# A change to a kernel

A Trainium2 kernel in raw Bass. Each change is traced through the code before it is run; then its result is given, and at the end why.

## The inputs

From the reference program:

~~~python
kernel_name = 'mk_adj_resnorm_d2_adj_r2_a782b7'
_drawn_inputs = setup_inputs
def setup_inputs(seed: int=0):
    np.random.seed(seed)
    _w = jnp.asarray
    def _rec_inputs():
        import jax
        import jax.numpy as jnp
        _gk = jax.random.key(seed)
        x = -0.0002928 + 1 * jax.random.normal(jax.random.fold_in(_gk, 1), (2048, 512), jnp.float32)
        _a = jax.random.bernoulli(jax.random.fold_in(_gk, 2), 0.00390625, (2048, 2048))
        _af = _a.astype(jnp.float32)
        adj = _af
        return (x, adj)
    x, adj = _rec_inputs()
    def _L0_gnn_setup():
        import jax, jax.numpy as jnp
        import numpy as np
        N = 2048
        D_IN = 512
        H = 16
        DH = D_IN // H
        ALPHA = 0.2
        MASK_VAL = -65500.0
        key = jax.random.key(seed)
        ks = jax.random.split(key, 7)
        x = jax.random.normal(ks[0], (N, D_IN), dtype=jnp.float32)
        adj = jax.random.randint(ks[1], (N, N), 0, 2).astype(jnp.float32)
        s = 1.0 / np.sqrt(D_IN)
        W_seq = jax.random.normal(ks[2], (D_IN, D_IN), dtype=jnp.float32) * s
        a1 = jax.random.normal(ks[3], (DH,), dtype=jnp.float32) / np.sqrt(DH)
        a2 = jax.random.normal(ks[4], (DH,), dtype=jnp.float32) / np.sqrt(DH)
        W_out = jax.random.normal(ks[5], (D_IN, D_IN), dtype=jnp.float32) * s
        b_out = jax.random.normal(ks[6], (D_IN,), dtype=jnp.float32) * 0.01
        return {'x': x, 'adj': adj, 'W_seq': W_seq, 'a1': a1, 'a2': a2, 'W_out': W_out, 'b_out': b_out}
    _L0_gnn_all = _L0_gnn_setup()
    _L0_gnn_in = {k: v for k, v in _L0_gnn_all.items() if k in ('W_seq', 'a1', 'a2', 'W_out', 'b_out')}
    del _L0_gnn_all
    def _L1_gnn_setup():
        import jax, jax.numpy as jnp
        import numpy as np
        N = 4096
        D = 512
        def adjacent_mat(adj):
            adj = adj + jnp.eye(adj.shape[0], dtype=adj.dtype)
            deg = jnp.sum(adj, axis=1)
            dinv = jnp.where(deg > 0, deg ** (-0.5), 0.0).astype(adj.dtype)
            return dinv[:, None] * adj * dinv[None, :]
        key = jax.random.key(seed)
        k1, k2 = jax.random.split(key)
        x = jax.random.normal(k1, (N, D), dtype=jnp.float32)
        Coefficient2 = 1e-08 * jnp.ones((N, N), dtype=jnp.float32)
        A = jax.random.uniform(k2, (N, N), dtype=jnp.float32)
        return {'x': x, 'Coefficient2': Coefficient2, 'A': A}
    _L1_gnn_all = _L1_gnn_setup()
    _L1_gnn_in = {k: v for k, v in _L1_gnn_all.items() if k in ()}
    del _L1_gnn_all
    return {'x': x, 'adj': adj, 'L0_gnn_W_seq': _L0_gnn_in['W_seq'], 'L0_gnn_a1': _L0_gnn_in['a1'], 'L0_gnn_a2': _L0_gnn_in['a2'], 'L0_gnn_W_out': _L0_gnn_in['W_out'], 'L0_gnn_b_out': _L0_gnn_in['b_out']}
def setup_inputs(seed=0):
    import zlib
    import numpy as np
    out = dict(_drawn_inputs(seed))
    spreads = {}
    factors = {}
    for name, (base, spread) in spreads.items():
        noise = np.random.default_rng([zlib.crc32(name.encode()), seed]).standard_normal(out[name].shape)
        drawn = base * np.exp(spread * noise) if base else spread * noise
        out[name] = jnp.asarray(drawn.astype(out[name].dtype))
    for name, factor in factors.items():
        out[name] = (out[name] * factor).astype(out[name].dtype)
    return out
~~~

## The kernel

This version passes the check below. Parts that the changes do not touch are left out, as marked.

~~~python
import concourse.bass as bass
from concourse import mybir
from contextlib import ExitStack
N, D, H = 2048, 512, 16
P = 128
NB = N // P
KB = D // P
# ... lines 8 to 36 stand in the diff
OWN_AT = [0, 2]
CUT_AT = [4, 5, 6, 7, 9]
AHEAD = 3
QCUTS = [0, 4, 8, 12, 14, NB]
Q = len(QCUTS) - 1
EARLY = KB - 1
# ... lines 43 to 47 left out
XCUTS = [0, 1, 2, 4, 8, 12, NB]
# ... lines 49 to 68 left out
def build(nc, x, x_turned, adj, w_seq, a1, a2, w_out, b_out, out):
    ctx = ExitStack()
    with ctx:
        def sb(name, shape, dt):
            return ctx.enter_context(nc.sbuf_tensor(name, shape, dt))
        def sem(name):
            return ctx.enter_context(nc.semaphore(name))
        K = 1024
        NST = 4
        adjT = sb("adjT", [P, NB, N], u8)
        S8 = sb("S8", [P, NB, N], u8)
        big = sb("big", [P, 64 * K], u8)
# ... lines 81 to 104 stand in the diff
        degp = sb("degp", [P, NB, 4], fp32)
        deg = sb("deg", [P, NB], fp32)
        dinv = sb("dinv", [P, NB], fp32)
        stats = sb("stats", [P, 2, 6], fp32)
        mv = sb("mv", [P, 4, 2], fp32)
        rstd = sb("rstd", [P, 4], fp32)
        G8 = big[:, 0:32 * K].rearrange("p (b n) -> p b n", b=NB)
        stage = big[:, 32 * K:64 * K].bitcast(fp32).rearrange("p (s n) -> p s n", s=NST)
        spare = vals[:, 1, :, :].rearrange("p b c -> p (b c)")
# ... lines 114 to 116 left out
        xT = seq[:, :, :, :].rearrange("p b h c -> p b (h c)")[:, :, 0:D].rearrange("p b (k i) -> p b k i", k=KB)
        W = rows[:, 1, :].rearrange("p (k n) -> p k n", k=KB)
# ... lines 119 to 121 left out
        masks = big[:, :].rearrange("p (s b n) -> p s b n", s=2, b=NB)
        z16 = big[:, 0:32 * K].bitcast(fp16).rearrange("p (b s n) -> p b s n", b=NB, s=2)
        r16 = big[:, 32 * K:64 * K].bitcast(fp16).rearrange("p (b s n) -> p b s n", b=NB, s=2)
        WO = big[:, 32 * K:40 * K].bitcast(fp32).rearrange("p (k n) -> p k n", k=KB)
# ... lines 126 to 130 left out
        vf = vals[:, :, :, :].rearrange("p s b c -> p (s b c)")[:, 0:6 * K].bitcast(fp32)
# ... lines 132 to 134 left out
        hid = seq[:, :, :, :].rearrange("p b h c -> p b (h c)")[:, :, 0:D]
        x1 = hid
        s_steps, s_rest = s_schedule()
# ... lines 138 to 144 stand in the diff
        bias_in = sem("bias_in")
        x_in = [sem(f"x_in{k}") for k in range(len(XCUTS) - 1)]
        adj_in = [sem(f"adj_in{k}") for k in range(NST)]
        consts = sem("consts")
# ... lines 149 to 164 left out
        s_ok = sem("s_ok")
# ... lines 166 to 168 left out
        prep = sem("prep")
# ... lines 170 to 174 left out
        e_in = sem("e_in")
        e_ok = sem("e_ok")
        scal_ok = sem("scal_ok")
        rows_in = [sem(f"rows_in{k}") for k in range(2)]
        act_masked = sem("act_masked")
# ... lines 180 to 192 stand in the diff
        deg_r = sem("deg_r")
        deg_ok = sem("deg_ok")
        wo_in = sem("wo_in")
# ... lines 196 to 220 left out
        block = ctx.enter_context(nc.Block())
# ... lines 222 to 224 left out
        def times_a(engine, s, done):
            engine.tensor_tensor(wtmp[:, s, :, :].rearrange("p k (h d) -> p (k h) d", d=DH),
                                 W.rearrange("p k (h d) -> p (k h) d", d=DH),
                                 a12[:, s, :].unsqueeze(1).broadcast_to((P, KB * H, DH)),
                                 ALU.mult).then_inc(done, 1)
# ... lines 230 to 232 left out
        def _(sp):
            def load_x(q):
                b0, b1 = XCUTS[q], XCUTS[q + 1]
                sp.dma_start(xT[:, b0:b1, :, :].rearrange("p b k i -> p b (k i)"), x_turned[:, b0:b1, :])\
# ... lines 237 to 240 left out
            sp.dma_start(a12[:, 0, :], a1.rearrange("(o d) -> o d", o=1).broadcast_to((P, DH))).then_inc(a12_in, 16)
            sp.dma_start(a12[:, 1, :], a2.rearrange("(o d) -> o d", o=1).broadcast_to((P, DH))).then_inc(a12_in, 16)
            for q in range(1, len(XCUTS) - 1):
                load_x(q)
            for b in range(NB):
# ... lines 246 to 249 left out
                if b == ROWS_OUT:
# ... lines 251 to 254 left out
                    sp.dma_start(rows[:, 0, :], a_dram[0:1, :].broadcast_to((P, N))).then_inc(rows_in[0], 16)
            sp.wait_ge(seq_mm, NB)
            sp.dma_start(rows[:, 1, :], a_dram[1:2, :].broadcast_to((P, N))).then_inc(rows_in[1], 16)
            with sp.Fori(0, (H - 2) // 2) as hp:
                for k in range(2):
                    h = hp * 2 + k
                    sp.wait_ge(masked, hp * (2 * NB) + NB * (k + 1))
                    sp.dma_start(rows[:, k, :], a_dram[bass.ds(h + 2, 1), :].broadcast_to((P, N)))\
                      .then_inc(rows_in[k], 16)
            sp.wait_ge(group_done, NG * H)
            sp.dma_start(WO, w_out.rearrange("(k p) n -> p k n", p=P)).then_inc(wo_in, 16)
            sp.dma_start(bias, b_out.rearrange("(o d) -> o d", o=1).broadcast_to((P, D))).then_inc(bias_in, 16)
            sp.wait_ge(group_done, NG * (H + 1))
# ... lines 268 to 273 left out
                sp.dma_start(out_v[b], o_sb[:, b % 2, :]).then_inc(out_done[b % 2], 16)
            for k in range(2):
                sp.wait_ge(out_done[k], 16 * NB // 2)
# ... lines 277 to 285 stand in the diff
            pool.affine_select(out=ident[:, :], in_=ident[:, :], compare_op=ALU.not_equal, fill=1.0,
                               base=0, pattern=[[-1, P]], channel_multiplier=1).then_inc(consts, 1)
            for k in range(KB):
# ... lines 289 to 291 left out
            def fill(b):
                pool.wait_ge(emp, b + 1)
                pool.wait_ge(adj_in[b % NST], 16 * (b // NST + 1))
                if b >= 2:
                    pool.wait_ge(adj_turned, 4 * (b - 1))
                pool.tensor_scalar(adjm[:, b % 2, :], stage[:, b % NST, :], empty[:, b:b + 1], ONE8,
# ... lines 298 to 361 stand in the diff
                    .then_inc(less1, 1)
            less_one(0)
            less_one(1)
            for n in range(2 * NB):
# ... lines 366 to 369 left out
                pool.tensor_scalar(rstd[:, s:s + 1], mv[:, s, 1:2], 1.0, EPS, ALU.mult, ALU.add).then_inc(var_ok, 1)
                pool.wait_ge(var_ok, n + 1)
                pool.tensor_tensor(rstd[:, s:s + 1], rstd[:, s:s + 1], chalf[:, 0:1], ALU.pow).then_inc(rstd_ok, 1)
        @block.scalar
        def _(act):
            def halve(b):
                act.wait_ge(adj_in[b % NST], 16 * (b // NST + 1))
                act.activation(G8[:, b, :].bitcast(fp8), stage[:, b % NST, :], ACT.Copy, scale=0.5,
                               accum_out=rsum[:, b:b + 1], saturate=False).then_inc(g_ok, 1)
            def adjt_out(b, c):
                act.wait_ge(adj_turned, 4 * b + c + 1)
                act.activation(adjT[:, 4 * c:4 * c + 4, b * P:(b + 1) * P].bitcast(fp8),
                               pb[2 + c][:, :].rearrange("p (j n) -> p j n", j=4),
                               ACT.Copy, saturate=False).then_inc(adjT_act, 1)
            def seq_out(b):
                act.wait_ge(seq_mm, b + 1)
                act.activation(seq[:, b, :, 0:DH], pb[b % 2][:, :].rearrange("p (h d) -> p h d", h=H),
                               ACT.Copy).then_inc(seq_ok, 1)
            for c in range(4):
                act.wait_ge(abrow_mm, c + 1)
                act.activation(abrow[:, c * CH:(c + 1) * CH], pb[4 + c][0:2 * H, :], ACT.Copy).then_inc(abrow_ok, 1)
                if c < AHEAD:
                    halve(c)
            for b in range(FIRST):
                seq_out(b)
# ... lines 395 to 413 stand in the diff
                            adjt_out(r, c)
                        if kind == "adj" and c == 2 and r + AHEAD < NB:
                            halve(r + AHEAD)
                seq_out(b)
                if b >= len(TURNED) - 1:
                    if compared == 0:
                        act.wait_ge(adjm_ok, NB)
                        act.wait_ge(adj_turned, 4 * NB)
                        act.wait_ge(rows_in[0], 16)
                    for _ in range((COMPS0 + [0] * NB)[b - len(TURNED) + 1]):
                        compare(1, compared, 0)
                        compared += 1
# ... lines 426 to 445 stand in the diff
                    act.wait_ge(o_mm, b - 1)
                act.activation(hT[:, b % 2, k0:k1, :],
                               pb[b % 2][:, k0 * P:k1 * P].rearrange("p (k n) -> p k n", k=k1 - k0),
                               ACT.Copy).then_inc(hT_ok, 1)
            def expo(b):
# ... lines 451 to 453 left out
                act.activation(t2[:, b % 2, :], t1[:, b % 4, :], ACT.Exp).then_inc(ex_ok, 1)
            def z_high(b):
                act.wait_ge(x1_ok, b + 1)
                act.activation(z16[:, b, 0, :], x1[:, b, :], ACT.Copy, scale=dinv[:, b:b + 1]).then_inc(z_hi_ok, 1)
            def lowpart(n, dst):
                act.wait_ge(lo32_ok, n + 1)
                act.activation(dst, t3[:, n % 2, :], ACT.Copy, scale=LOW).then_inc(part_ok, 1)
            for b in range(2):
                turn(b, b + 1, 0, EARLY)
            for b in range(2):
                turn(b, b + 3, EARLY, KB)
# ... lines 465 to 473 left out
            def lowsum(n):
# ... lines 475 to 477 left out
                act.activation(t2[:, n % 2, :], pb[bank_of(n) + 1][:, :], ACT.Copy, scale=1.0 / LOW)\
# ... lines 479 to 485 left out
        def _(dve):
# ... lines 487 to 490 left out
            for s, product in ((1, wmul), (0, wmul1)):
                dve.wait_ge(product, 1)
# ... lines 493 to 501 stand in the diff
                dve.scalar_tensor_tensor(G8[:, b, b * P:(b + 1) * P].bitcast(fp8), ident[:, :], 0.5,
                                         G8[:, b, b * P:(b + 1) * P].bitcast(fp8),
                                         ALU.mult, ALU.add, saturate=False).then_inc(g_done, 1)
            for b in range(AHEAD - 1):
                halved(b)
            def maximum():
                ab_v = pb[7][:, :].rearrange("p (b s h) -> p b s h", s=2, h=H)
                dve.wait_ge(ab_mm, 1)
                dve.tensor_copy(up[:, :, :], ab_v[:, :, 0, :]).then_inc(ab_ok, 1)
# ... lines 511 to 514 left out
                dve.tensor_scalar(negb[:, :, :], bcol[:, :, :], -1.0, None, ALU.mult).then_inc(prep, 1)
            def top_of():
                dve.wait_ge(top_turned, 1)
                dve.tensor_reduce(top[:, 0:1], pb[6][0:H, 0:P], axis=AX.X, op=ALU.max).then_inc(top_ok, 1)
                dve.wait_ge(top_ok, 1)
                dve.tensor_scalar(top[:, 1:1 + H], ident[0:H, 0:H], top[:, 0:1], None, ALU.mult).then_inc(top_ok, 1)
            def less_max():
                dve.wait_ge(top_mm, 1)
                dve.tensor_copy(bmax[:, :], pb[6][:, P:P + H]).then_inc(bmax_ok, 1)
                dve.wait_ge(bmax_ok, 1)
# ... lines 525 to 533 stand in the diff
                                pb[2 + c][:, :].rearrange("p (j n) -> p j n", j=4),
                                saturate=False).then_inc(adjT_dve, 1)
            def s_out(n, r, c, bank):
                dve.wait_ge(s_turned, n + 1)
                dve.scalar_tensor_tensor(S8[:, r, c * CH:(c + 1) * CH].bitcast(fp8), bank[:, :], 1.0,
                                         G8[:, r, c * CH:(c + 1) * CH].bitcast(fp8), ALU.mult, ALU.add,
                                         accum_out=degp[:, r, c:c + 1], saturate=False).then_inc(s_ok, 1)
            def own_compare(slot, t, h):
                dve.tensor_scalar(masks[:, slot, t, :], rows[:, 1 - slot, :], negb[:, t, bass.ds(h, 1)],
                                  ONE8, ALU.is_gt, ALU.mult).then_inc(dve_cmp, 1)
            def cut(slot, t):
                m = masks[:, slot, t, :].bitcast(u32)
                dve.tensor_tensor(m, m, adjT[:, t, :].bitcast(u32), ALU.bitwise_and).then_inc(masked, 1)
            n = own = cuts = 0
            for b in range(FIRST, NB):
                if b == MAX_AT:
                    maximum()
                if b == LESS_AT:
# ... lines 552 to 558 stand in the diff
                for k, small in enumerate(beside(b, todo)):
                    for kind, r, c in small:
                        if kind == "s":
                            s_out(n, r, c, pb[s_bank(n)])
                            n += 1
                        elif c % 2:
# ... lines 565 to 570 left out
                    if quarter == 0:
                        dve.wait_ge(rows_in[0], 16)
# ... lines 573 to 575 left out
                    if quarter in OWN_AT:
                        own_compare(1, NACT0 + own, 0)
                        own += 1
                    if quarter in CUT_AT:
                        dve.wait_ge(act_masked, cuts + 1)
# ... lines 581 to 593 stand in the diff
                    own_compare(slot, nact + s, h)
                dve.wait_ge(act_masked, acts + (s + 1))
                cut(slot, s)
# ... lines 597 to 609 stand in the diff
                dve.wait_ge(act_masked, t + 1)
                cut(1, t)
# ... lines 612 to 651 stand in the diff
            def stat(n, src):
                dve.wait_ge(mv_ok, n)
# ... lines 654 to 658 left out
            def elu(b):
# ... lines 660 to 662 left out
                dve.scalar_tensor_tensor(e, e, 1.0, xres[:, b % 2, :], ALU.min, ALU.add).then_inc(elu_ok, 1)
                dve.wait_ge(elu_ok, b + 1)
                dve.scalar_tensor_tensor(t, t, 0.0, e, ALU.max, ALU.add).then_inc(res_ok, 1)
                dve.wait_ge(res_ok, b + 1)
                stat(b, t)
            def left_over(n, src, scal, high):
                if n >= 2:
                    dve.wait_ge(part_ok, n - 1)
                dve.scalar_tensor_tensor(t3[:, n % 2, :], src, scal, high, ALU.mult, ALU.subtract)\
                   .then_inc(lo32_ok, 1)
            def norm(b):
                dve.wait_ge(rstd_ok, b + 1)
                dve.tensor_scalar(x1[:, b, :], t1[:, b % 4, :], mv[:, b % 4, 0:1], rstd[:, b % 4:b % 4 + 1],
                                  ALU.subtract, ALU.mult).then_inc(x1_ok, 1)
# ... lines 677 to 681 left out
            dve.wait_ge(prep, 4)
# ... lines 683 to 697 left out
            for b in range(NB):
                total(b)
                dve.tensor_scalar(r16[:, b, 0, :], t1[:, b % 4, :], dinv[:, b:b + 1], None, ALU.mult).then_inc(hi_ok, 1)
                dve.wait_ge(hi_ok, b + 1)
                left_over(NB + b, t1[:, b % 4, :], dinv[:, b:b + 1], r16[:, b, 0, :])
            def scale_out(b):
# ... lines 704 to 707 left out
                dve.tensor_scalar(o_sb[:, b % 2, :], t1[:, n % 4, :], mv[:, n % 4, 0:1],
                                  rstd[:, n % 4:n % 4 + 1], ALU.subtract, ALU.mult).then_inc(o_ok, 1)
            for b in range(NB):
                n = NB + b
                t, part = t1[:, n % 4, :], t2[:, n % 2, :]
# ... lines 713 to 725 left out
        def _(pe):
            i8m = ident8[:, :]
            pe.sem_inc(group_done, NG)
            def project(b, k):
# ... lines 730 to 735 left out
                last = pe.matmul(pb[b % 2][:, :], xT[:, b, k, :], W[:, k, :], start=(k == 0), stop=(k == KB - 1))
                if k == KB - 1:
                    last.then_inc(seq_mm, 1)
            def turn_adj(b, c):
# ... lines 740 to 743 left out
                for j in range(4):
                    jb = 4 * c + j
                    last = pe.matmul(pb[2 + c][:, j * P:(j + 1) * P],
                                     adjm[:, b % 2, jb * P:(jb + 1) * P].bitcast(fp8), i8m,
                                     start=(j == 0), stop=(j == 3), skip_group_check=True)
                last.then_inc(adj_turned, 1)
            def turn_s(n, r, c):
                bank, k = pb[s_bank(n)], n - s_first
# ... lines 752 to 754 left out
                if k in (4, 5):
                    pe.wait_ge(s_ok, s_first)
                elif k >= 6:
                    pe.wait_ge(s_ok, n - 5)
                elif k < 0 and n >= 2:
                    pe.wait_ge(s_ok, n - 1)
                for j in range(4):
                    last = pe.matmul(bank[:, j * P:(j + 1) * P],
                                     G8[:, 4 * c + j, r * P:(r + 1) * P].bitcast(fp8), i8m,
                                     start=(j == 0), stop=(j == 3), skip_group_check=True)
                last.then_inc(s_turned, 1)
# ... lines 766 to 769 left out
            for c in range(4):
                for b in range(4 * c, 4 * c + 4):
                    if b >= FIRST and b in XCUTS:
                        pe.wait_ge(x_in[XCUTS.index(b)], 16)
                for k in range(KB):
# ... lines 775 to 781 stand in the diff
                    pe.wait_ge(abrow_ok, 2)
                if b == TURN_AT:
                    pe.wait_ge(abrow_ok, 4)
                    for j in range(NB):
                        last = pe.matmul(pb[7][:, j * 2 * H:(j + 1) * 2 * H], abrow[:, j * P:(j + 1) * P],
                                         ident[0:2 * H, 0:2 * H], start=True, stop=True)
                    last.then_inc(ab_mm, 1)
# ... lines 789 to 795 left out
                for k in range(KB):
                    project(b, k)
                    if b == TOP_AT and k == 0:
                        pe.wait_ge(bmax_p, 1)
                        pe.transpose(pb[6][0:H, 0:P], bmaxp[:, :], ident[:, :]).then_inc(top_turned, 1)
                    if b == TOP_AT and k == KB - 1:
                        pe.wait_ge(top_ok, 2)
                        pe.matmul(pb[6][:, P:P + H], ones16[:, :], top[:, 1:1 + H], start=True, stop=True)\
                          .then_inc(top_mm, 1)
                    for kind, r, c in quarters[k]:
                        if kind == "adj":
# ... lines 807 to 815 left out
            pe.wait_ge(adjT_dve, 2 * NB)
            pe.wait_ge(seq_ok, NB)
# ... lines 818 to 850 stand in the diff
                last.then_inc(h_turned, 1)
            def project_out(b, k0, k1):
                for k in range(k0, k1):
                    last = pe.matmul(pb[2 + b % 2][:, :], hT[:, b % 2, k, :], WO[:, k, :],
# ... lines 855 to 870 stand in the diff
                if 2 <= b + 1 < NB:
                    pe.wait_ge(hT_ok, b + 2)
# ... lines 873 to 876 left out
                project_out(b, EARLY if b < 2 else 0, KB)
            def term(n, s, jb, left, right):
                b = n % NB
                last = pe.matmul(pb[bank_of(n) + s][:, :], left[:, jb, b * P:(b + 1) * P].bitcast(fp8),
                                 right[:, jb, s, :], start=(jb == 0), stop=(jb == NB - 1))
                if jb == NB - 1:
                    last.then_inc(p2_mm if s == 0 else p2_mm_low, 1)
            def two_products(n, left, right, ready):
                if n >= 3:
                    pe.wait_ge(p2_sum, n - 2)
                for jb in range(NB):
                    pe.wait_ge(part_ok, ready + jb + 1)
                    for m in (n, n + 1):
                        term(m, 1, jb, left, right)
                        term(m, 0, jb, left, right)
            def product(n, left, right):
                if n >= 4:
                    pe.wait_ge(p2_sum, n - 3)
# ... lines 895 to 901 stand in the diff
                product(n, S8, z16)
            two_products(NB, adjT, r16, NB)
            for n in range(NB + 2, 2 * NB):
                product(n, adjT, r16)
_INS = ["x", "adj", "L0_gnn_W_seq", "L0_gnn_a1", "L0_gnn_a2", "L0_gnn_W_out", "L0_gnn_b_out"]
def kernel(**inputs):
# ... lines 908 to 913 left out
    for name in _INS:
        a = _np.ascontiguousarray(inputs[name])
        arrays[f"in_{name}"] = a
        args.append(nc.dram_tensor(f"in_{name}", a.shape, _mybir.dt.from_np(a.dtype), kind="ExternalInput").ap())
    out = nc.dram_tensor("out_0", (N, D), fp32, kind="ExternalOutput").ap()
    turned = _np.ascontiguousarray(arrays["in_x"].reshape(NB, P, KB, P).transpose(3, 0, 2, 1)).reshape(P, NB, D)
    arrays["in_x_turned"] = turned
    args.insert(1, nc.dram_tensor("in_x_turned", turned.shape, fp32, kind="ExternalInput").ap())
# ... lines 922 to 924 left out
~~~

## The check

Each version is built for the chip and then run in the instruction-level simulator with its race detector on. The run must end, and the outputs must be finite and agree with the reference within bounds. A version can fail by a data race, a semaphore race, a deadlock, NaN or inf, wrong values, a read of memory that it has not written, or a refusal by the build. The simulator fills memory that was never written with NaN and refuses most reads of bytes that still belong to an earlier tile.

## Change 1, to the kernel above

~~~diff
--- before.py
+++ after.py
@@ -8,29 +8,32 @@
 DH = D // H
 C = DH + 1
 CH = 512
-IPB = 2
+IPB = 4
 NG = NB // IPB
 VC = 2 * C
 GC = 2 * VC
-LAG = 3
-NACT = 9
+IW = CH // IPB
+NACT = 11
 NDVE = NB - NACT
 NACT0 = 12
 NDVE0 = NB - NACT0
 LOW = 2.0 ** 11
+VLOW = 2.0 ** 7
 VSCALE = 64.0
 EPS = 1e-5
 ALPHA = 0.2
 fp32 = mybir.dt.float32
 fp16 = mybir.dt.float16
 fp8 = mybir.dt.float8e4
+fp8w = mybir.dt.float8e5
 u8 = mybir.dt.uint8
 i8 = mybir.dt.int8
 u32 = mybir.dt.uint32
 ALU = mybir.AluOpType
 ACT = mybir.ActivationFunctionType
 AX = mybir.AxisListType
-ONE8 = 56.0
+ONE8 = 8.0
+ADJ1 = 2.0 ** -6
 SPS = 8
 SPS_END = 6
 COMPS0 = [3, 3, 2]
@@ -81,24 +84,21 @@
         seq = sb("seq", [P, NB, H, C], fp32)
         rows = sb("rows", [P, 2, N], fp32)
         vals = sb("vals", [P, 2, NB, 3 * VC], fp16)
-        R = sb("R", [P, NB, 2, C], fp32)
+        Rl = sb("Rl", [P, NB, C], fp32)
         Nm = sb("Nm", [P, NB, C], fp32)
-        Wt = sb("Wt", [P, NB, C], fp32)
-        ones16 = sb("ones16", [H, P], fp32)
+        Wt = sb("Wt", [P, NB, 2, C], fp32)
         up = sb("up", [P, NB, H], fp32)
         bcol = sb("bcol", [P, NB, H], fp32)
         negb = sb("negb", [P, NB, H], fp32)
         vv = sb("vv", [P, 2, NB, H], fp32)
         ident = sb("ident", [P, P], fp32)
         ident8 = sb("ident8", [P, P], fp8)
-        low = sb("low", [P, 2, IPB, 2, C], fp32)
         recip = sb("recip", [P, NB], fp32)
-        cneg1 = sb("cneg1", [P, NB], fp32)
         chalf = sb("chalf", [P, NB], fp32)
-        cfac = sb("cfac", [P, 3], fp32)
         bmax = sb("bmax", [P, H], fp32)
         bmaxp = sb("bmaxp", [P, H], fp32)
         top = sb("top", [H, 1 + H], fp32)
+        ones16 = sb("ones16", [H, P], fp32)
         rsum = sb("rsum", [P, NB], fp32)
         empty = sb("empty", [P, NB], fp32)
         full = sb("full", [P, NB], fp32)
@@ -138,7 +138,10 @@
         s_first = sum(len(todo) for todo, _ in s_steps[:len(TURNED)])
         def s_bank(n):
             return 6 + n % 2 if n < s_first else 2 + (n - s_first) % 6
-        pb = [ctx.enter_context(nc.psum_tensor(f"pb{k}", [P, CH], fp32)) for k in range(8)]
+        psum = ctx.enter_context(nc.psum_tensor("pb", [P, 8, CH], fp32))
+        pb = [psum[:, k, :] for k in range(8)]
+        def sums(k, part):
+            return psum[:, NG * k:NG * (k + 1), :].rearrange("p b (i w) -> p (b i) w", i=IPB)[:, :, part * C:(part + 1) * C]
         a_dram = nc.dram_tensor("a_rows", (H, N), fp32, kind="Internal").ap()
         w_in = [sem(f"w_in{k}") for k in range(KB)]
         a12_in = sem("a12_in")
@@ -180,13 +183,17 @@
         dve_cmp = sem("dve_cmp")
         masked = sem("masked")
         built = sem("built")
-        vals1_ok = sem("vals1_ok")
+        weighted_ok = sem("weighted_ok")
+        high_ok = sem("high_ok")
+        rest_ok = sem("rest_ok")
         vals_ok = sem("vals_ok")
         group_done = sem("group_done")
         low_ok = sem("low_ok")
-        banks_free = sem("banks_free")
-        r_free = sem("r_free")
-        fin = sem("fin")
+        low_read = sem("low_read")
+        scaled_ok = sem("scaled_ok")
+        banks_read = sem("banks_read")
+        recip_ok = sem("recip_ok")
+        hid_ok = sem("hid_ok")
         last_sums = sem("last_sums")
         last_recip = sem("last_recip")
         last_ok = sem("last_ok")
@@ -277,9 +284,6 @@
         @block.gpsimd
         def _(pool):
             pool.memset(ident[:, :], 0.0).then_inc(consts, 1)
-            pool.memset(cneg1[:, :], -1.0).then_inc(consts, 1)
-            for k, value in enumerate((1.0, LOW, -1.0)):
-                pool.memset(cfac[:, k:k + 1], value).then_inc(consts, 1)
             pool.memset(chalf[:, :], -0.5).then_inc(consts, 1)
             pool.memset(ones16[:, :], 1.0).then_inc(consts, 1)
             pool.wait_ge(consts, 1)
@@ -298,64 +302,36 @@
                                    ALU.add, ALU.mult).then_inc(adjm_ok, 1)
             for b in range(NB):
                 fill(b)
-            def factor(k, blocks, columns):
-                return cfac[:, k:k + 1].unsqueeze(1).broadcast_to((P, blocks, columns))
-            def build_values(h, before, slot, j0, j1, last=None):
+            def first_values(before, j0, j1):
                 n, nb = before, j1 - j0
-                w, dst = Wt[:, j0:j1, :], vals[:, slot, j0:j1, :]
-                for kind in (1, 0):
-                    c0 = 0 if kind == 0 else 2 * VC
-                    if kind == 0 and last is None:
-                        pool.wait_ge(built, n)
-                    elif kind == 0:
-                        pool.wait_ge(vals1_ok, last)
-                    pool.tensor_tensor(w, seq[:, j0:j1, bass.ds(h, 1), :],
-                                       vv[:, kind, j0:j1, bass.ds(h, 1)].broadcast_to((P, nb, C)),
+                w, t, dst = Wt[:, j0:j1, 0, :], Wt[:, j0:j1, 1, :], vals[:, 0, j0:j1, :]
+                for kind in (0, 1):
+                    c0 = kind * C
+                    pool.wait_ge(built, n)
+                    pool.tensor_tensor(w, seq[:, j0:j1, 0, :], vv[:, kind, j0:j1, 0:1].broadcast_to((P, nb, C)),
                                        ALU.mult).then_inc(built, 1)
                     pool.wait_ge(built, n + 1)
-                    pool.tensor_tensor(dst[:, :, c0:c0 + C], w, factor(0, nb, C), ALU.mult).then_inc(built, 1)
+                    pool.tensor_scalar(dst[:, :, c0:c0 + C], w, 1.0 / VLOW, None, ALU.mult).then_inc(built, 1)
                     pool.wait_ge(built, n + 2)
-                    pool.tensor_tensor(w, w, dst[:, :, c0:c0 + C], ALU.subtract).then_inc(built, 1)
+                    pool.tensor_scalar(t, dst[:, :, c0:c0 + C], VLOW, None, ALU.mult).then_inc(built, 1)
                     pool.wait_ge(built, n + 3)
-                    pool.tensor_tensor(dst[:, :, c0 + C:c0 + VC], w, factor(1, nb, C), ALU.mult)\
-                        .then_inc(vals1_ok if last is not None and kind == 1 else built, 1)
-                    n = n + (3 if last is not None and kind == 1 else 4)
+                    pool.tensor_tensor(dst[:, :, VC + c0:VC + c0 + C], w, t, ALU.subtract).then_inc(built, 1)
+                    n += 4
                 pool.wait_ge(built, n)
-                pool.tensor_tensor(dst[:, :, VC:2 * VC], dst[:, :, 2 * VC:3 * VC], factor(2, nb, VC),
-                                   ALU.mult).then_inc(built if last is None else vals_ok, 1)
-            def finish(h, groups, before, frees):
-                pool.wait_ge(banks_free, groups)
-                pool.tensor_tensor(R[:, :, 1, :], R[:, :, 1, :],
-                                   up[:, :, bass.ds(h, 1)].broadcast_to((P, NB, C)), ALU.mult).then_inc(fin, 1)
-                pool.wait_ge(fin, before + 1)
-                pool.tensor_tensor(Nm[:, :, :], R[:, :, 0, :], R[:, :, 1, :], ALU.add).then_inc(r_free, 1)
-                pool.wait_ge(r_free, frees)
-                pool.tensor_tensor(recip[:, :], Nm[:, :, DH], cneg1[:, :], ALU.pow).then_inc(fin, 1)
-                pool.wait_ge(fin, before + 2)
-                pool.tensor_tensor(hid[:, :, bass.ds(h * DH, DH)], Nm[:, :, 0:DH],
-                                   recip[:, :].unsqueeze(2).broadcast_to((P, NB, DH)), ALU.mult).then_inc(fin, 1)
-            pool.sem_inc(r_free, 1)
-            pool.wait_ge(scal_ok, 1)
+                pool.tensor_scalar(dst[:, :, GC:GC + VC].rearrange("p b (s c) -> p b s c", s=2),
+                                   dst[:, :, 0:GC].rearrange("p b (s k c) -> p b s k c", s=2, k=2)[:, :, :, 1, :],
+                                   -1.0, None, ALU.mult).then_inc(built, 1)
+            pool.wait_ge(scal_ok, 2)
             for q in range(Q):
                 j0, j1 = QCUTS[q], QCUTS[q + 1]
                 pool.wait_ge(seq_ok, j1)
                 pool.memset(seq[:, j0:j1, :, DH:C], 1.0).then_inc(ones_in, 1)
                 pool.wait_ge(ones_in, q + 1)
-                build_values(0, 9 * q, 0, j0, j1, 1 if q == Q - 1 else None)
-            b0 = 9 * Q - 2
-            with pool.Fori(0, H // 2 - 1) as hp:
-                for k in range(2):
-                    pool.wait_ge(vals_ok, hp * 2 + (k + 1))
-                    pool.wait_ge(group_done, hp * (2 * NG) + NG * (k + 1))
-                    build_values(hp * 2 + (k + 1), hp * 14 + (b0 + 7 * k), (k + 1) % 2, 0, NB,
-                                 hp * 2 + (k + 2))
-                    finish(hp * 2 + k, hp * (2 * NG) + (8 + NG * (k + 1)), hp * 6 + 3 * k, hp * 2 + (k + 2))
+                first_values(9 * q, j0, j1)
+            pool.wait_ge(built, 9 * Q)
+            pool.sem_inc(vals_ok, 1)
             pool.wait_ge(deg_r, 1)
             pool.tensor_tensor(dinv[:, :], deg[:, :], chalf[:, :], ALU.pow).then_inc(deg_ok, 1)
-            pool.wait_ge(vals_ok, H - 1)
-            pool.wait_ge(group_done, NG * (H - 1))
-            build_values(H - 1, b0 + 7 * (H - 2), 1, 0, NB, H)
-            finish(H - 2, 8 + NG * (H - 1), 3 * (H - 2), H)
             def less_one(b):
                 pool.wait_ge(xres_in[b % 2], 16 * (b // 2 + 1))
                 pool.tensor_scalar(xres[:, b % 2, :], xres[:, b % 2, :], -1.0, 1.0, ALU.add, ALU.mult)\
@@ -395,19 +371,21 @@
             def compare(slot, t, h):
                 act.activation(masks[:, slot, t, :].bitcast(i8), rows[:, 1 - slot, :], ACT.Sign,
                                bias=negb[:, t, bass.ds(h, 1)], scale=-1.0).then_inc(act_masked, 1)
-            def lows(n, g):
-                act.wait_ge(group_done, n + (NG + 1))
-                act.wait_ge(banks_free, n + 7)
-                act.activation(low[:, g % 2], pb[g][:, 0:IPB * GC].rearrange(
-                    "p (i k s c) -> p i k s c", i=IPB, k=2, s=2)[:, :, :, 1, :], ACT.Copy,
-                    scale=1.0 / LOW).then_inc(low_ok, 1)
+            def late(k, heads):
+                act.wait_ge(group_done, (heads + 1) * NG)
+                act.wait_ge(low_read, heads)
+                act.activation(Rl[:, :, :], sums(k, 2), ACT.Copy, scale=1.0 / VLOW).then_inc(low_ok, 1)
+            def last_late(k, g):
+                blocks = slice(IPB * g, IPB * (g + 1))
+                act.wait_ge(group_done, H * NG + g + 1)
+                act.activation(Rl[:, blocks, :], sums(k, 2)[:, blocks, :], ACT.Copy, scale=1.0 / VLOW).then_inc(low_ok, 1)
             compared = 0
             for b in range(FIRST, NB):
                 if b == EXP_AT:
                     act.wait_ge(e_in, 1)
                     act.activation(vv[:, 0, :, :], bcol[:, :, :], ACT.Exp).then_inc(e_ok, 1)
                     act.activation(vv[:, 1, :, :], bcol[:, :, :], ACT.Exp, scale=ALPHA).then_inc(e_ok, 1)
-                    act.activation(up[:, :, :], Wt[:, :, 0:H], ACT.Exp, scale=ALPHA - 1.0).then_inc(e_ok, 1)
+                    act.activation(up[:, :, :], Wt[:, :, 0, 0:H], ACT.Exp, scale=ALPHA - 1.0).then_inc(e_ok, 1)
                 for k, small in enumerate(beside(b, s_steps[b][0])):
                     for kind, r, c in small:
                         if kind == "adj" and c % 2 == 0:
@@ -426,20 +404,20 @@
             for t in range(compared, NACT0):
                 compare(1, t, 0)
             act.wait_ge(s_ok, 4 * NB)
-            def head(h, n, k, next_rows, last):
-                if not last:
-                    act.wait_ge(rows_in[(k + 1) % 2], next_rows)
-                    act.wait_ge(group_done, n + NG)
-                for t in range(NG + LAG):
-                    if t < NACT and not last:
-                        compare(k, t, h + 1)
-                    if t >= LAG:
-                        lows(n + (t - LAG), t - LAG)
+            def head(h, k, next_rows):
+                act.wait_ge(rows_in[(k + 1) % 2], next_rows)
+                for t in range(NACT):
+                    compare(k, t, h + 1)
+            act.wait_ge(group_done, NG)
+            head(0, 0, 16)
             with act.Fori(0, H // 2 - 1) as hp:
-                head(hp * 2, hp * (2 * NG), 0, hp * 16 + 16, False)
-                head(hp * 2 + 1, hp * (2 * NG) + NG, 1, hp * 16 + 32, False)
-            head(H - 2, NG * (H - 2), 0, 16 * (H // 2), False)
-            head(H - 1, NG * (H - 1), 1, 0, True)
+                for k, h0 in ((1, 1), (0, 2)):
+                    late(1 - k, hp * 2 + h0)
+                    head(hp * 2 + h0, k, hp * 16 + 16 * (1 + (h0 + 1) // 2))
+            late(0, H - 1)
+            act.wait_ge(low_read, H)
+            for g in range(NG):
+                last_late(1, g)
             def turn(b, count, k0, k1):
                 act.wait_ge(h_turned, count)
                 if b >= 2:
@@ -493,9 +471,9 @@
                 dve.tensor_reduce(wab[:, :, s * H:(s + 1) * H],
                                   wtmp[:, s, :, :].rearrange("p k (h d) -> p k h d", d=DH),
                                   axis=AX.X, op=ALU.add).then_inc(wab_ok, 1)
-            dve.wait_ge(consts, 8)
+            dve.wait_ge(consts, 4)
             dve.tensor_copy(ident8[:, :], ident[:, :], saturate=False).then_inc(consts, 1)
-            dve.wait_ge(consts, 9)
+            dve.wait_ge(consts, 5)
             def halved(b):
                 dve.wait_ge(g_ok, b + 1)
                 dve.tensor_scalar(empty[:, b:b + 1], rsum[:, b:b + 1], 0.0, None, ALU.is_equal).then_inc(emp, 1)
@@ -525,9 +503,9 @@
                 bm = bmax[:, :].unsqueeze(1).broadcast_to((P, NB, H))
                 dve.wait_ge(prep, 1)
                 dve.tensor_tensor(bcol[:, :, :], bcol[:, :, :], bm, ALU.subtract).then_inc(prep, 1)
-                dve.tensor_tensor(Wt[:, :, 0:H], up[:, :, :], bm, ALU.add).then_inc(prep, 1)
+                dve.tensor_tensor(Wt[:, :, 0, 0:H], up[:, :, :], bm, ALU.add).then_inc(prep, 1)
                 dve.wait_ge(prep, 3)
-                dve.tensor_scalar(Wt[:, :, 0:H], Wt[:, :, 0:H], 0.0, None, ALU.max).then_inc(e_in, 1)
+                dve.tensor_scalar(Wt[:, :, 0, 0:H], Wt[:, :, 0, 0:H], 0.0, None, ALU.max).then_inc(e_in, 1)
             def adjt_out(b, c):
                 dve.wait_ge(adj_turned, 4 * b + c + 1)
                 dve.tensor_copy(adjT[:, 4 * c:4 * c + 4, b * P:(b + 1) * P].bitcast(fp8),
@@ -552,7 +530,9 @@
                     less_max()
                 if b == SCALE_AT:
                     dve.wait_ge(e_ok, 3)
-                    dve.tensor_scalar(vv[:, :, :, :], vv[:, :, :, :], VSCALE, None, ALU.mult).then_inc(scal_ok, 1)
+                    for kind, sign in ((0, 1.0), (1, -1.0)):
+                        dve.tensor_scalar(vv[:, kind, :, :], vv[:, kind, :, :], sign * VSCALE * VLOW, None,
+                                          ALU.mult).then_inc(scal_ok, 1)
                 todo, have = s_steps[b]
                 if todo:
                     dve.wait_ge(g_done, have)
@@ -581,13 +561,15 @@
                         cut(1, cuts)
                         cuts += 1
             dve.wait_ge(emp, NB)
-            dve.tensor_scalar(full[:, :], empty[:, :], -1.0, 1.0, ALU.mult, ALU.add).then_inc(prep, 1)
+            dve.tensor_scalar(full[:, :], empty[:, :], -1.0 / ADJ1, 1.0 / ADJ1, ALU.mult, ALU.add).then_inc(prep, 1)
             for r, c in s_rest:
                 s_out(n, r, c, pb[s_bank(n)])
                 n += 1
             dve.wait_ge(s_ok, 4 * NB)
             dve.tensor_reduce(deg[:, :], degp[:, :, :], axis=AX.X, op=ALU.add).then_inc(deg_r, 1)
-            dve.sem_inc(banks_free, 8)
+            dve.sem_inc(low_read, 1)
+            dve.sem_inc(banks_read, 2)
+            dve.sem_inc(hid_ok, 1)
             def slot_step(slot, s, h, acts, cmps, nact=NACT):
                 own = s < NB - nact
                 if own:
@@ -597,13 +579,59 @@
                 if own:
                     dve.wait_ge(dve_cmp, cmps + (s + 1))
                     cut(slot, nact + s)
-            def take(n, g, head_no):
-                if g == 0:
-                    dve.wait_ge(r_free, head_no)
-                dve.wait_ge(low_ok, n + 1)
-                hi = pb[g][:, 0:IPB * GC].rearrange("p (i k s c) -> p i k s c", i=IPB, k=2, s=2)[:, :, :, 0, :]
-                dve.tensor_tensor(R[:, IPB * g:IPB * (g + 1), :, :], hi, low[:, g % 2], ALU.add)\
-                   .then_inc(banks_free, 1)
+            def weighted(h):
+                dve.tensor_tensor(Wt[:, :, :, :], seq[:, :, bass.ds(h, 1), :].broadcast_to((P, NB, 2, C)),
+                                  vv[:, :, :, bass.ds(h, 1)].rearrange("p k b o -> p b k o").broadcast_to((P, NB, 2, C)),
+                                  ALU.mult).then_inc(weighted_ok, 1)
+            def high(slot, heads):
+                dve.wait_ge(weighted_ok, heads)
+                dve.tensor_scalar(vals[:, slot, :, 0:VC], Wt[:, :, :, :].rearrange("p b k c -> p b (k c)"), 1.0 / VLOW,
+                                  None, ALU.mult).then_inc(high_ok, 1)
+            def rest(slot, heads):
+                dve.wait_ge(high_ok, heads)
+                dve.scalar_tensor_tensor(vals[:, slot, :, VC:GC], vals[:, slot, :, 0:VC], -VLOW,
+                                         Wt[:, :, :, :].rearrange("p b k c -> p b (k c)"),
+                                         ALU.mult, ALU.add).then_inc(rest_ok, 1)
+            def negated(slot, heads):
+                dve.wait_ge(rest_ok, heads)
+                dve.tensor_scalar(vals[:, slot, :, GC:GC + VC].rearrange("p b (s c) -> p b s c", s=2),
+                                  vals[:, slot, :, 0:GC].rearrange("p b (s k c) -> p b s k c", s=2, k=2)[:, :, :, 1, :],
+                                  -1.0, None, ALU.mult).then_inc(vals_ok, 1)
+            def joined(k, heads):
+                dve.wait_ge(group_done, (heads + 1) * NG)
+                dve.wait_ge(low_ok, heads)
+                dve.wait_ge(hid_ok, heads)
+                dve.tensor_tensor(Nm[:, :, :], sums(k, 1), Rl[:, :, :], ALU.add).then_inc(low_read, 1)
+            def scaled(h, heads):
+                dve.wait_ge(low_read, heads + 1)
+                dve.tensor_tensor(Nm[:, :, :], Nm[:, :, :], up[:, :, bass.ds(h, 1)].broadcast_to((P, NB, C)),
+                                  ALU.mult).then_inc(scaled_ok, 1)
+            def whole(k, heads):
+                dve.wait_ge(scaled_ok, heads)
+                dve.tensor_tensor(Nm[:, :, :], sums(k, 0), Nm[:, :, :], ALU.add).then_inc(banks_read, 1)
+            def inverse(heads):
+                dve.wait_ge(banks_read, heads + 2)
+                dve.reciprocal(recip[:, :], Nm[:, :, DH]).then_inc(recip_ok, 1)
+            def divided(h, heads):
+                dve.wait_ge(recip_ok, heads)
+                dve.tensor_tensor(hid[:, :, bass.ds(h * DH, DH)], Nm[:, :, 0:DH],
+                                  recip[:, :].unsqueeze(2).broadcast_to((P, NB, DH)), ALU.mult).then_inc(hid_ok, 1)
+            def values(h, slot, made):
+                weighted(h)
+                high(slot, made)
+                rest(slot, made)
+                negated(slot, made)
+            def finish_and_values(h, heads, slot):
+                dve.wait_ge(rest_ok, heads - 1)
+                weighted(h + 1)
+                joined(1 - slot, heads - 1)
+                scaled(h - 1, heads - 1)
+                high(slot, heads)
+                whole(1 - slot, heads - 1)
+                rest(slot, heads)
+                inverse(heads - 1)
+                negated(slot, heads)
+                divided(h - 1, heads - 1)
             for s in range(own, NDVE0):
                 own_compare(1, NACT0 + s, 0)
             for t in range(cuts, NACT0):
@@ -612,40 +640,45 @@
             for s in range(NDVE0):
                 dve.wait_ge(dve_cmp, s + 1)
                 cut(1, NACT0 + s)
-            def last_step(g):
-                if g == 0:
-                    dve.wait_ge(fin, 3 * (H - 1))
+            def head(h, k, next_rows, acts, cmps):
+                dve.wait_ge(rows_in[(k + 1) % 2], next_rows)
+                for s in range(NACT):
+                    slot_step(k, s, h + 1, acts, cmps)
+            dve.wait_ge(vals_ok, 1)
+            dve.wait_ge(group_done, NG)
+            values(1, 1, 1)
+            head(0, 0, 16, NACT0, NDVE0)
+            with dve.Fori(0, H // 2 - 1) as hp:
+                for k, h0 in ((1, 1), (0, 2)):
+                    finish_and_values(hp * 2 + h0, hp * 2 + h0 + 1, 1 - k)
+                    head(hp * 2 + h0, k, hp * 16 + 16 * (1 + (h0 + 1) // 2),
+                         hp * (2 * NACT) + (NACT0 + NACT * h0), hp * (2 * NDVE) + (NDVE0 + NDVE * h0))
+            def last_group(g, h, k):
                 blocks = slice(IPB * g, IPB * (g + 1))
-                dve.wait_ge(banks_free, 8 + NG * (H - 1) + g + 1)
-                dve.tensor_tensor(R[:, blocks, 1, :], R[:, blocks, 1, :],
-                                  up[:, blocks, H - 1:H].broadcast_to((P, IPB, C)), ALU.mult).then_inc(last_sums, 1)
+                done = NG * h + g + 1
+                dve.wait_ge(low_ok, H + g)
+                dve.wait_ge(group_done, NG + done)
+                dve.tensor_tensor(Nm[:, blocks, :], sums(k, 1)[:, blocks, :], Rl[:, blocks, :], ALU.add)\
+                   .then_inc(last_sums, 1)
                 dve.wait_ge(last_sums, 2 * g + 1)
-                dve.tensor_tensor(Nm[:, blocks, :], R[:, blocks, 0, :], R[:, blocks, 1, :], ALU.add)\
-                   .then_inc(last_sums, 1)
-            def head(h, hn, n, k, next_rows, acts, cmps, last):
-                if not last:
-                    dve.wait_ge(rows_in[(k + 1) % 2], next_rows)
-                    dve.wait_ge(group_done, n + NG)
-                for s in range(NG + LAG):
-                    if s < NACT and not last:
-                        slot_step(k, s, h + 1, acts, cmps)
-                    if s >= LAG:
-                        take(n + (s - LAG), s - LAG, hn)
-                        if last:
-                            last_step(s - LAG)
-            with dve.Fori(0, H // 2 - 1) as hp:
-                head(hp * 2, hp * 2 + 1, hp * (2 * NG), 0, hp * 16 + 16,
-                     hp * (2 * NACT) + NACT0, hp * (2 * NDVE) + NDVE0, False)
-                head(hp * 2 + 1, hp * 2 + 2, hp * (2 * NG) + NG, 1, hp * 16 + 32,
-                     hp * (2 * NACT) + (NACT0 + NACT), hp * (2 * NDVE) + (NDVE0 + NDVE), False)
-            head(H - 2, H - 1, NG * (H - 2), 0, 16 * (H // 2), NACT0 + NACT * (H - 2),
-                 NDVE0 + NDVE * (H - 2), False)
-            head(H - 1, H, NG * (H - 1), 1, 0, 0, 0, True)
-            dve.wait_ge(last_sums, 2 * NG)
+                dve.tensor_tensor(Nm[:, blocks, :], Nm[:, blocks, :], up[:, blocks, h:h + 1].broadcast_to((P, IPB, C)),
+                                  ALU.mult).then_inc(last_sums, 1)
+                dve.wait_ge(last_sums, 2 * g + 2)
+                dve.tensor_tensor(Nm[:, blocks, :], sums(k, 0)[:, blocks, :], Nm[:, blocks, :], ALU.add)\
+                   .then_inc(last_ok, 1)
+            joined(0, H - 1)
+            scaled(H - 2, H - 1)
+            whole(0, H - 1)
+            inverse(H - 1)
+            divided(H - 2, H - 1)
+            dve.wait_ge(hid_ok, H)
+            for g in range(NG):
+                last_group(g, H - 1, 1)
+            dve.wait_ge(last_ok, NG)
             dve.reciprocal(recip[:, :], Nm[:, :, DH]).then_inc(last_recip, 1)
             dve.wait_ge(last_recip, 1)
             dve.tensor_tensor(hid[:, :, (H - 1) * DH:H * DH], Nm[:, :, 0:DH],
-                              recip[:, :].unsqueeze(2).broadcast_to((P, NB, DH)), ALU.mult).then_inc(last_ok, 1)
+                              recip[:, :].unsqueeze(2).broadcast_to((P, NB, DH)), ALU.mult).then_inc(hid_ok, 1)
             def lin(b):
                 dve.wait_ge(o_mm, b + 1)
                 dve.tensor_tensor(t1[:, b % 4, :], pb[2 + b % 2][:, :], bias, ALU.add).then_inc(t_ok, 1)
@@ -775,7 +808,7 @@
                     last = pe.matmul(pb[4 + c][0:2 * H, :], wab[:, k, :], xT[:, 4 * c:4 * c + 4, k, :],
                                      start=(k == 0), stop=(k == KB - 1))
                 last.then_inc(abrow_mm, 1)
-            pe.wait_ge(consts, 9)
+            pe.wait_ge(consts, 5)
             n = 0
             for b in range(FIRST, NB):
                 if b == FIRST:
@@ -818,33 +851,36 @@
             def gate(bank, clear):
                 pe.matmul(bank[:, CH - 1:CH], adjT[:, 0, 0:2 * P].bitcast(fp16), adjT[:, 0, 0:2].bitcast(fp16),
                           start=clear, stop=True, skip_group_check=True)
-            def head(n, k, hn, tiles):
+            def head(heads, k, tiles):
                 slot = 1 - k
-                pe.wait_ge(vals1_ok, hn)
+                pe.wait_ge(vals_ok, heads)
+                pe.wait_ge(banks_read, heads)
                 for g in range(NG):
-                    pe.wait_ge(banks_free, n + (g + 1))
-                    gate(pb[g], True)
+                    bank = pb[NG * k + g]
+                    gate(bank, True)
                     for i in range(IPB):
                         ib = IPB * g + i
                         for jb in range(NB):
-                            pe.matmul(pb[g][:, i * GC + VC:(i + 1) * GC],
-                                      adjT[:, jb, ib * P:(ib + 1) * P].bitcast(fp8),
-                                      vals[:, k, jb, GC:GC + VC], start=False, stop=False, skip_group_check=True)
-                pe.wait_ge(vals_ok, hn)
+                            pe.matmul(bank[:, i * IW + C:i * IW + C + VC],
+                                             adjT[:, jb, ib * P:(ib + 1) * P].bitcast(fp8),
+                                             vals[:, k, jb, GC:GC + VC], start=False, stop=False, skip_group_check=True)
                 pe.wait_ge(masked, tiles)
-                gate(pb[0], False)
+                gate(pb[NG * k], False)
                 for g in range(NG):
+                    bank = pb[NG * k + g]
                     for i in range(IPB):
                         ib = IPB * g + i
                         for jb in range(NB):
-                            last = pe.matmul(pb[g][:, i * GC:(i + 1) * GC],
-                                             masks[:, slot, jb, ib * P:(ib + 1) * P].bitcast(fp8),
-                                             vals[:, k, jb, 0:GC], start=False, stop=(jb == NB - 1),
-                                             skip_group_check=True)
+                            mask = masks[:, slot, jb, ib * P:(ib + 1) * P]
+                            pe.matmul(bank[:, i * IW:i * IW + VC], mask.bitcast(fp8), vals[:, k, jb, 0:VC],
+                                      start=False, stop=False, skip_group_check=True)
+                            last = pe.matmul(bank[:, i * IW:i * IW + VC], mask.bitcast(fp8w), vals[:, k, jb, VC:GC],
+                                             start=False, stop=(jb == NB - 1), skip_group_check=True)
                     last.then_inc(group_done, 1)
+            pe.wait_ge(s_ok, 4 * NB)
             with pe.Fori(0, H // 2) as hp:
-                head(hp * (2 * NG), 0, hp * 2 + 1, hp * (2 * NB) + NB)
-                head(hp * (2 * NG) + NG, 1, hp * 2 + 2, hp * (2 * NB) + 2 * NB)
+                head(hp * 2 + 1, 0, hp * (2 * NB) + NB)
+                head(hp * 2 + 2, 1, hp * (2 * NB) + 2 * NB)
             def turn_h(b, k0, k1):
                 for k in range(k0, k1):
                     last = pe.transpose(pb[b % 2][:, k * P:(k + 1) * P], hid[:, b, k * P:(k + 1) * P], ident[:, :])
@@ -855,16 +891,15 @@
                                      start=(k == 0), stop=(k == KB - 1))
                 if k1 == KB:
                     last.then_inc(o_mm, 1)
-            pe.wait_ge(banks_free, 8 + NG * (H - 1) + 4)
-            pe.wait_ge(fin, 3 * (EARLY * P // DH))
+            pe.wait_ge(banks_read, 2 + (H - 1))
+            pe.wait_ge(hid_ok, 1 + EARLY * P // DH)
             for b in range(2):
                 turn_h(b, 0, EARLY)
             pe.wait_ge(wo_in, 16)
             for b in range(2):
                 pe.wait_ge(hT_ok, b + 1)
                 project_out(b, 0, EARLY)
-            pe.wait_ge(fin, 3 * (H - 1))
-            pe.wait_ge(last_ok, 1)
+            pe.wait_ge(hid_ok, 1 + H)
             for b in range(2):
                 turn_h(b, EARLY, KB)
             for b in range(NB):
@@ -895,7 +930,6 @@
                 for s in (1, 0):
                     for jb in range(NB):
                         term(n, s, jb, left, right)
-            pe.wait_ge(banks_free, 8 + NG * H)
             two_products(0, S8, z16, 0)
             pe.wait_ge(t_ok, NB)
             for n in range(2, NB):
~~~

### Trace

1. The hunks, in order.
 - Constants: IPB 2→4, so NG = 4; IW = 128; NACT 9→11, NDVE 5; ONE8 56→8; new ADJ1 = 2^-6, VLOW = 128, fp8w = float8e5; LAG is gone.
 - Buffers: R, low, cneg1, cfac go; Rl is new; Wt gains a kind dimension.
 - PSUM: one tensor of 8 banks, `pb[k]` as slices, and `sums(k, part)`.
 - Semaphores: vals1_ok, banks_free, r_free, fin go; weighted_ok, high_ok, rest_ok, low_read, scaled_ok, banks_read, recip_ok, hid_ok arrive.
 - Pool: consts memsets fewer; `first_values` for head 0 only; later heads move to DVE.
 - ACT: `late`, `last_late`, new `head`. DVE: consts waits, scaling, `full`, per-head chain, last group. PE: heads alternate bank halves; waits renamed.

2. Consts count. Pool now increments: ident memset 1, chalf 2, ones16 3, affine_select 4. DVE waits 4, then the ident8 copy makes 5; PE waits 5. Before: 1+1+3+1+1+1 = 8, and 9. The counts agree. Pool's own `wait_ge(consts, 1)` follows three memsets. Could it pass on another memset's increment before the ident memset completes? The old code had the same form with seven increments. Queues on this engine are in order, and per core the ident memset precedes the affine_select; each core owns its own partitions. The wait line is unchanged, and completion is reported in issue order on a FIFO engine, so it closes.

3. Values of masks. ONE8 = 8.0. In float8e4 (bias 7) 56 is byte 0x66. Here `own_compare` and adjm write ONE8 to u8 tiles, so the byte is 8 = 0x08: exponent field 1, mantissa 0, giving 2^-6 in e4m3 with bias 7: ADJ1. The old byte 56 = 0x38 is 1.0. In e5m2, 0x08 is exponent field 2, bias 15: 2^-13. Ratio 2^-7 = 1/VLOW. High uses vals/VLOW with mask 2^-6; rest uses unscaled with mask 2^-13 = 2^-6/128. So high·2^-6 + rest·2^-13 = 2^-6(high + rest/VLOW), where high = w/128 and rest = w − 128·high. The sum is 2^-6·w/128. Consistent.

4. Does adjT hold exactly 0x08? adjm byte 8 is read as fp8 2^-6, turned through PE by ident8 to 2^-6 in fp32, written as fp8 by ACT or DVE: byte 0x08, a normal number. `cut` ANDs mask bytes with adjT. ACT's Sign writes i8: +1 = 0x01, −1 = 0xFF, 0. Old adjT byte was 0x38; 0x01 & 0x38 = 0, 0xFF & 0x38 = 0x38. With 0x08: 0x01 & 0x08 = 0 and 0xFF & 0x08 = 0x08. DVE's byte 8 & 8 = 8. It closes. `fill` adds empty then multiplies by ONE8, so an empty row is all ones, and `full` compensates: (1−empty)/ADJ1 = 64(1−empty), undoing 2^-6 for the pass-2 use of adjT. `full` uses −1/ADJ1·empty + 1/ADJ1: right, if full is the only scale there; its use is in an elided line.

5. Negated part and signs. vv kind 1 has sign −1, so vals kind 1 = −(beta part). Layout of vals: [hi0, hi1, lo0, lo1, neg] with C = 33, VC = 66, GC = 132. neg = −[hi1, lo1]: view 0:GC as (s k c), k=1, which gives s=0 hi1, s=1 lo1. So neg = +beta[hi, lo]. PE's first matmul writes columns C..C+VC = 33..99 with neg, using adjT at 2^-6: hi into part 1, lo into part 2. The mask matmuls write 0..66: part 0 += mask·kind 0, part 1 += mask·(−beta). Part 1 = (all − masked) beta hi, including both hi and lo of the masked part; part 2 = lo under adjT, scaled 2^-6, needing 1/VLOW: Rl = part2/128. Sum: part1 + Rl. Right. Then × up, + part 0. Head width 99 ≤ IW = 128; i=3 starts at 384 and ends at 483 < 511, so the gate's column 511 is outside.

6. Magnitudes in fp16. vv·64·128 ×seq, up to exp(b − max) ≤ 1, seq about 4: w up to 8192·4 ≈ 33000 in fp32; high = ≤ 256; rest = w − 128·high: error ≤ 128·2^-11·256 ≈ 16. Fine. Normalisation cancels the scale, since the ones column (DH) is scaled alike. Empty denominators are avoided by the filled rows. The mask is e5 fp8 against fp16 moving data, the same mixing as e4 in the passing code.

7. Gate. `adjT[:,0,0:2P].bitcast(fp16)` yields [128,128] fp16; bytes 0x0808, 0x0008, 0x0800 are finite. Against a 2-byte slice. The output goes to column 511 with start clear: it clears the bank's bits, as the Trainium skill on PSUM states for a `first_mm` matmul (whole bank, written quadrants). Later matmuls with start=False overwrite where clear. The second gate with clear False adds into column 511, unread. It stands as a synchronising instruction.

8. Is the mask dependency covered? PE `wait_ge(masked, tiles)` with hp·32+16, +32. Head 1 needs masked 16 (slot 1 for head 0). `masked` gets 12 cuts plus 4 own = 16 first; then per head 11 ACT cuts + 5... `slot_step` has s over NACT = 11, own when s < 5: 11+5 = 16. Good. The act counts: acts = NACT0 = 12 + 11·h. Head 0 call: acts 12, cmps 4. In the loop h0=1: 12+11 = 23, cmps 4+5 = 9; hp step 22 and 10. ACT issues 11 per head. Good.

9. Mask slot reuse. Head h+1's masks go to slot k while PE uses slot 1−k for head h. head(0,0) writes slot 0, last used by nothing but G8 (32 K of big), read by S transposition on PE; ACT waits group_done NG. group_done starts at NG by `sem_inc`, so NG passes at once. ACT has `wait_ge(s_ok, 4*NB)`. In the loop, ACT's `late(1−k, heads)` waits group_done (heads+1)·NG, i.e. head heads−1 finished: for heads=1, head 0 done, then writes slot 1. Good. DVE's `joined` waits the same. DVE's `finish_and_values` begins by `weighted(h+1)` then joined. Good.

10. Rows: ACT/DVE wait rows_in[(k+1)%2]. head(0,0): rows_in[1] ≥ 16; reads rows[:,1]. h0=1,k=1: rows_in[0] ≥ hp·16+32: the second fill. h0=2,k=0: rows_in[1] ≥ 16(1+1) = 32. SP issues hp 0..6: rows[0] for h+2 at masked ≥ 16. Head 1's next rows at hp=6: 96+32 = 128; rows_in[0] total 16·8 = 128. rows_in[1] at hp=6: 128, total 8. Rows 0 overwritten after masked 16, all head-0 compares done. Fine. W occupies rows[:,1], overwritten after seq_mm NB.

11. vals slots. Head h+1 values go to slot (1−k). h0=1: builds head 2 in slot 0 after group_done for head 0 (joined waits 2NG). `high` is after joined. Good. `weighted` overwrites Wt: previous rest must have read it: `wait_ge(rest_ok, heads−1)`, heads=2 → 1. Good. negated reads vals only. values(1,1,1) made=1 waits weighted_ok 1. Wt was used by Pool: DVE waits vals_ok 1 after Pool's `built 9Q`. vals slot 1 aliases `spare`, used early in elided lines; vals_ok is late. PE head heads waits vals_ok: 1 from Pool, then head 2 from values(1): heads=2. In the loop hp=6, h0=2: h=14, builds head 15, vals_ok 16. Good.

12. Does DVE hang? values(1) then head(0): masks for head 1. PE head 1 (heads=1): banks_read ≥ 1, presets 2; head 2: 2; head 3 needs 3: whole of head 0. Loop heads: finish(h=1, heads=2): joined(0, 1) waits group_done 2NG, low_ok 1, hid_ok 1 (preset 1). ACT late(0,1) waits low_read 1 (preset 1). Scaled waits low_read 2; whole scaled_ok 1; inverse banks_read 3; divided recip_ok 1; next joined hid_ok 2. Closed. The preset by dve.sem_inc precedes nothing asynchronous pending on those sems.

13. Banks: heads alternate 0-3 and 4-7. ACT's late and DVE's joined on one bank: ordered by low_ok. DVE reads banks k while PE writes others. ACT late for next head reads other half. PE's first writes to 0-3 after s_ok 4NB, added as a wait. Other pb readers done? seq_ok, adjT_dve, and an elided wait for adjT_act. The DVE reads of pb[6], pb[7] precede s_out. Good.

14. DVE `sums` spans four banks with one PSUM input; Rl SBUF. `scalar_tensor_tensor` in weighted: seq broadcast on dims [P,NB,1,C]→[P,NB,2,C]; vv rearranged "p k b o -> p b k o" gives NB,2,1: fine. AP dims: three free, C innermost. `negated` input: b, s, c: fine. `sums(k,0)[:, blocks]`: (b i) merge: strides 512 and 128·4 match (IPB·IW = CH), so it merges. Good.

15. Last head. joined(0,15) → whole etc. for head 14; hid_ok preset 1 + 15 = 16 = H after divided(14); DVE waits H. last_late: group_done 16·4+g+1; low_ok 15 from late, then 16+g: matches H+g. ACT waits low_read H = 1+15. Last group done: NG·15+g+1+4 = 64+g+1. On bank 4+g while PE writes 5+g: separate banks. ACT's last_late(g+1) is on another bank. Last hid gives hid_ok 17 = 1+H: PE waits that. PE's early turn waits banks_read 17: heads 0..14 give 2+15; writes pb[0], pb[1]. hid_ok 1+12 covers columns 0..383. project_out writes pb[2], pb[3], also read. Fine.

16. Pass-2 reuse: removed `banks_free 8+NG·H` before two_products, which write banks by bank_of. Banks 4-7 last read by last_group; hid_ok 1+H, waited by PE earlier, follows last_ok NG. Closed. WO DMA into big at 32 K waits group_done NG·H = 64: head 14 done, whose masks sat in slot 1 (heads=15, k=0). Head 15 uses slot 0. bias and the vf views over vals wait elsewhere: `bias` stands in an elided line; its DMA had the same group_done guard meaning heads 0..14. If in vals slot 0, head 14 read it, done. Slot 0's last writer, negated for head 14, is earlier. Rows are free after masked 256: is that implied? Masks for head 15 are cut only before PE head 15, unordered with group_done 64: the diff does not move this.

17. Space: removed R 4224, low 1056, cneg1 64, cfac 12; added Rl 2112, Wt 2112. Net falls by 1132 bytes.

18. Pool: `first_values` built counts: per kind 4, plus one: 9 per quarter, Q = 5, built 45. Within it Pool waits n..n+3 then n+4. WAR on t: next kind's w overwrite waits built n. Good. scal_ok 2 both scalings. Pool dinv writes after deg_r, unaffected.

19. Weighing. No step left an open fault. The riskiest new access is ACT's multi-bank `late` read beside DVE and PE, closed by `group_done (heads+1)*NG`, `low_ok` and `banks_read`. The remaining doubt is elided views and e5/fp16 mixing. The forecast is a pass.

Verdict before the run: it passes the check (chance of passing: 77 in 100).

### Result

The version failed with a data race.

~~~text
PsumBankConflict: PSUM bank conflict (core 0): DVE READ(pb) and the earlier PE WRITE(pb) both use PSUM bank 4, partitions 0-31, and nothing orders them: the earlier instruction is PE instruction #1434 and engine DVE is only synchronized with PE instructions through #1383.
Prior Instruction I-4219 :  PE Matmult out=[dt.float32@pb_set+2465:[[4096, 128], [1, 66]]] in=[dt.float16@vals_set+3498:[[6336, 128], [1, 66]], dt.float8e4@adjT_set+2432:[[32768, 128], [1, 128]]] start_tensor_calc=False stop_tensor_calc=False tile_size=(128, 128) tile_position=(0, 0) 
Current Instruction I-1610 : DVE TensorTensor wait:S[hid_ok]>=R[DVE_tmp_1591] out=[dt.float32@Nm_set:[[528, 128], [1, 528]]] in=[dt.float32@pb_set+2081:[[4096, 128], [128, 16], [1, 33]], dt.float32@Rl_set:[[528, 128], [1, 528]]] op=AluOpType.add  update:S[low_read]++1
~~~

## Trying a fix

DVE's add reads `pb_set+2081`, which is 4·512 + 33: `sums(1, 1)`, banks 4 to 7. The earlier PE matmul writes `pb_set+2465`, column 417 of bank 4, with `vals_set+3498` and `adjT_set+2432`: slot 1, `jb` 1, `ib` 3, so PE `head` with `k` 1. In the loop's first turn DVE has `h0` 1, `k` 1, so `finish_and_values` gets `slot` 0 and finishes head 0, whose sums stand in banks 0 to 3. The added line `joined(1 - slot, heads - 1)` picks banks 4 to 7, where head 1 is accumulating; `group_done` at 2·NG covers head 0 only. `whole(1 - slot, heads - 1)` repeats the slip. Heads `h + 1` and `h - 1` have one parity, so both reads need `slot`. A stronger wait would order the access but still read the wrong head.

~~~diff
--- before.py
+++ after.py
@@ -625,8 +625,8 @@
                 dve.wait_ge(rest_ok, heads - 1)
                 weighted(h + 1)
-                joined(1 - slot, heads - 1)
+                joined(slot, heads - 1)
                 scaled(h - 1, heads - 1)
                 high(slot, heads)
-                whole(1 - slot, heads - 1)
+                whole(slot, heads - 1)
                 rest(slot, heads)
                 inverse(heads - 1)
~~~

Both reads now take the half that `group_done` covers and that ACT's `late(1 - k, ...)` reads; PE returns to that half only after `banks_read`, which `whole` raises. The calls after the loop, `joined(0, H - 1)`, `whole(0, H - 1)` and `last_group(g, H - 1, 1)`, already name the right halves. No count or space changes. What remains is a later fault hidden by the early stop: the values, the left-out views over `vals`, or the use of `full`. A pass is likelier. Chance of passing: 84 in 100.

The patched version passed the check.

The run bears out the slip in the half index and shows no second fault behind it. The patched version was not run on a chip. The patch cures the fault: both reads take the half of the head being finished, with no wait added and nothing of the change given up. The two edits ran together, so neither is proven alone. The printed code shows no other place to mend.

## Why change 1 failed

The rule that decides the case comes from the code: a wait on a count protects a read of a head's sums only if the bank index names a head that the count covers. PE's `head` puts each head's sums in the half of its parity, and `slot` in `finish_and_values` has the parity of head h-1.

Before the change no half had to be chosen. Each head used `pb[g]`. `take` read it after `low_ok`, which came after `lows` had waited for that group's `group_done`, and PE waited for `banks_free` before it wrote the bank again.

A chip would get wrong values. The Trainium skill's PSUM page reports error 1004 and mostly wrong data for a TensorE write against a VectorE read on one bank and quadrant. Without overlap the values read would still not be the sums of head h-1 (not run).

The trace in hindsight. Step 12 went wrong. It wrote "finish(h=1, heads=2): joined(0, 1)" without substituting the arguments through `finish_and_values(..., 1 - k)`; the printed code gives `joined(1, 1)`. The second turn, with k=0 and slot 1, reads half 0 for head 1, wrong again.

Step 9 checked only the semaphore value of `joined`. Step 13 then rested on the false index: "DVE reads banks k while PE writes others". Setting ACT's `late(1 - k, ...)` beside DVE's `joined(1 - slot, ...)`, with slot already 1 - k, shows that they read opposite halves for the same head.

The epilogue's `joined(0, H - 1)` and `last_group(g, H - 1, 1)`, in step 15, do name the right halves, and the patched version leaves them alone.

Step 2 also claimed that completion is "reported in issue order" on Pool; the Trainium skill gives FIFO queues there and warns that consecutive Pool instructions are no barrier between cores. That part of the step did not cause this failure. Step 14 names `scalar_tensor_tensor` in `weighted`, where the code calls `tensor_tensor`; that slip had no part in the failure either.

To carry over. When a change alternates bank halves by head, substitute the loop's actual arguments through each helper call, and match every reader's bank numbers with the head whose completion its wait covers; a correct wait count says nothing about the index.
